# A change to a kernel

A Trainium2 kernel in raw Bass. Each change is traced through the code before it is run; then its result is given, and at the end why.

## The inputs

From the reference program:

~~~python
kernel_name = 'mk_seq_preln_d1_jaxref_r4_7fe4c6'
~~~

The reference program's inputs, by name, type and shape:

~~~text
L0_attn_x: float32 [2, 4096, 256]
L0_attn_ln1_g: float32 [256]
L0_attn_ln1_b: float32 [256]
L0_attn_wq: float32 [256, 256]
L0_attn_wk: float32 [256, 256]
L0_attn_wv: float32 [256, 256]
L0_attn_wo: float32 [256, 256]
L0_attn_ln2_g: float32 [256]
L0_attn_ln2_b: float32 [256]
L0_attn_w1: float32 [256, 1024]
L0_attn_w2: float32 [1024, 256]
L0_ffn_CB: float32 [256, 256]
L0_ffn_SCB: float32 [256]
L0_ffn_bias: float32 [256]
~~~

## The kernel

This version passes the check below. Parts that the changes do not touch are left out, as marked.

~~~python
from contextlib import ExitStack
import concourse.bass as bass
from concourse import mybir
F32 = mybir.dt.float32
F32R = mybir.dt.float32r
I8 = mybir.dt.int8
I32 = mybir.dt.int32
ALU = mybir.AluOpType
ACT = mybir.ActivationFunctionType
AX = mybir.AxisListType
P = 128
D = 256
KT = D // P
FF = 1024
MT = FF // P
HEAD = 16
GH = P // HEAD
CHUNK = 512
TT = CHUNK // P
EPS = 1e-5
STEP = 0.1
KVW = P + 1
NDW = P + GH
SLOTS = 4
def wait(eng, sem, value):
    if isinstance(value, int) and value <= 0:
        return
    eng.wait_ge(sem, value)
def hold(eng, held):
    eng.sem_inc(held, 1)
def build(nc, x, ln1_g, ln1_b, wq, wk, wv, wo, ln2_g, ln2_b, w1, w2, cb, scb, bias, out):
    B, S, _ = x.shape
    CHUNKS = B * S // CHUNK
    PER_SEQ = S // CHUNK
    PAIRS = CHUNKS // 2
    x_v = x.rearrange("b s d -> (b s) d").rearrange("(c p j) d -> c p (j d)", p=P, j=TT)
    out_v = out.rearrange("b s d -> (b s) d").rearrange("(c p j) d -> c p (j d)", p=P, j=TT)
    CE = TT * D
    W1_AT, W2_AT, CB_AT = 0, KT * FF, KT * FF + MT * D
    W2ND = CB_AT + KT * D
    SLICES = PAIRS - 2
    SLICE = W2ND // SLICES
    ctx = ExitStack()
    with ctx:
        def sb(name, shape, dt=F32):
            return ctx.enter_context(nc.sbuf_tensor(name, shape, dt))
        def sem(name):
            return ctx.enter_context(nc.semaphore(name))
        def carve(arena):
            at = [0]
            def take(n):
                at[0] += n
                return arena[:, at[0] - n:at[0]]
            return take
        phi = sb("phi_q", [P, CHUNKS * CE])
        w_hi = sb("w_hi", [P, W2ND], F32R)
        w_lo = sb("w_lo", [P, W2ND], F32R)
# ... lines 58 to 60 left out
        kv = sb("kv_blocks", [P, B * KT * NDW])
        phi_now = sb("phi_q_now", [P, CE])
        ident = sb("ident", [P, P])
        mask = sb("head_mask", [P, P])
# ... lines 65 to 71 left out
        mv1 = [sb(f"mean_var_1{p}", [P, TT * 2]) for p in range(2)]
        mv2 = sb("mean_var_2", [P, TT * 2])
        mv3 = sb("mean_var_3", [P, TT * 2])
        u1 = [sb(f"pow_arg_1{p}", [P, 2 * TT]) for p in range(2)]
        sc1 = [sb(f"scale_shift_1{p}", [P, 4 * TT]) for p in range(2)]
        u2, u3, r2, r3 = (sb(n, [P, TT]) for n in ("pow_arg_2", "pow_arg_3", "rstd_2", "rstd_3"))
        st2 = sb("ln0_scale_shift_now", [P, 2 * TT])
        den = sb("den", [P, 2 * KT * GH])
        rden = sb("rden", [P, 2 * KT * GH])
        table_in, table_out = sb("table_in", [1, 2]), sb("table_out", [1, 2])
        k8 = sb("grid_index", [P, 2, CHUNK], I8)
        h_bias = sb("w1_bias_in_steps", [P, MT])
        f_arena = sb("f32_arena", [P, 6 * CE + 4 * D + SLOTS * (D + KT * KVW) + W2ND])
        r_arena = sb("f32r_arena", [P, 10 * CE], F32R)
        take = carve(f_arena)
        x1 = [take(CE) for _ in range(2)]
        n1 = take(CE)
        a1 = take(CE)
        e_q, relu_q = take(CE), take(CE)
        e_k = [take(D) for _ in range(2)]
        relu_k = [take(D) for _ in range(2)]
        phi_k = [take(D) for _ in range(SLOTS)]
        v_one = [take(KT * KVW) for _ in range(SLOTS)]
        w_raw = take(W2ND)
        take = carve(f_arena)
        x2 = [take(CE) for _ in range(2)]
        take(CE)
        xz, xp, xb, ot = (take(CE) for _ in range(4))
        tf = [take(CHUNK) for _ in range(2)]
        scb_b, bias_b = take(D), take(D)
        take(KT * KVW * SLOTS - 2 * D)
        yb, at_, y2, nt = (take(CE) for _ in range(4))
        take = carve(r_arena)
        n_hi, n_lo = zip(*((take(CE), take(CE)) for _ in range(2)))
        wq_hi, wq_lo = take(KT * D), take(KT * D)
        wkv_hi, wkv_lo = take(KT * 2 * D), take(KT * 2 * D)
        take = carve(r_arena)
        h_hi, h_lo, s_hi, s_lo = (take(CE) for _ in range(4))
        t_hi, t_lo = [take(CHUNK) for _ in range(SLOTS)], [take(CHUNK) for _ in range(SLOTS)]
        s0_hi, s0_lo = take(CE), take(CE)
        def spare(c, n):
            return phi[:, (CHUNKS - 1 - c) * CE:(CHUNKS - 1 - c) * CE + n]
        wq_raw, wkv_raw, wo_raw, cb_raw = spare(3, KT * D), spare(2, KT * 2 * D), spare(1, KT * D), spare(0, KT * D)
        zeros = e_q
        psum = ctx.enter_context(nc.psum_tensor("psum", [P, 8, CHUNK], F32))
        def bank(b):
            return psum[:, b, :]
        TP, QB, PP, KV = 0, 2, 4, 6
        AB, BB, SA, SB2 = 0, 2, 4, 6
        def is_chunk(c, n):
            return isinstance(c, int) and c == n
        def of_chunk(c, usual, first):
            return first if is_chunk(c, 0) else usual
        def within(c):
            return not isinstance(c, int) or c < CHUNKS
        names = """held_pool held_vector kv_zeroed ident_made masks_made half_made cb_turned cb_copied wq_hi_done wkv_hi_done wo_hi_done wq_lo_done
            wkv_lo_done tables_ready w2_half xb_half xp_half bn_half mv_half u_half pow_half n_half turned_half s_hi_half s_lo_half cb_half ot_half out_half
# ... lines 129 to 131 left out
            stats_now y_ready phi_copied num_tile den_plus den_inv attn_tile attn_turned s_hi_a s_lo_a
            o_done y2_ready bn2 mv2_ready u2_ready pow2 n2_ready n2_turned h_bias_turned h_bias_ready h_hi_ready h_lo_ready
            w1_tile grid_ready t_ready t_hi_ready t_lo_v t_lo_p w2_tile xz_ready xp_ready bn3 mv3_ready u3_ready
            pow3 n3_ready n3_turned s_hi_c s_lo_c cb_done ot_ready xb_ready out_ready scb_scaled""".split()
        s = {n: sem(n) for n in names}
        loaded = {n: sem("loaded_" + n) for n in "wq wk wv wo cb w1 w2 ln scb bias".split()}
# ... lines 138 to 140 left out
        def fm(a):
            return a.rearrange("p (k n) -> p k n", k=KT)
        def tm(a):
            return a.rearrange("p (j d) -> p j d", j=TT)
        def splits(it):
            return not isinstance(it, int) or it < SLICES
        def half_tm(a, h):
            return a[:, h * (CE // 2):(h + 1) * (CE // 2)]
        def half_fm(a, h):
            return fm(a)[:, :, h * (CHUNK // 2):(h + 1) * (CHUNK // 2)]
        def chunk(a, c, n=CE):
            return a[:, bass.ds(c * n, n)]
        block = ctx.enter_context(nc.Block())
# ... lines 154 to 169 left out
            def load(c, p):
                sp.dma_start(x2[p], x_v[bass.ds(c, 1)].rearrange("a p n -> (a p) n")).then_inc(x2_loaded[p], 16)
            def store(c):
                sp.wait_ge(s["out_ready"], c + 2)
                sp.dma_start(out_v[bass.ds(c, 1)].rearrange("a p n -> (a p) n"), xb).then_inc(stored, 16)
# ... lines 175 to 198 left out
        def _(g):
# ... lines 200 to 204 left out
            def power1(c, p):
                var = mv1[p][:, 1:2 * TT:2]
                wait(g, s["mv1_ready"], c + 1)
                hold(g, s["held_pool"])
                nc.gpsimd.tensor_scalar(u1[p][:, 0:TT], var, 1.0, EPS, ALU.mult, ALU.add)
                nc.gpsimd.tensor_scalar(u1[p][:, TT:2 * TT], var, 1.0 + EPS, EPS * EPS, ALU.mult, ALU.add).then_inc(s["u1_ready"], 1)
                g.wait_ge(s["u1_ready"], c + 1)
                if p == 0 and isinstance(c, int) and c == 0:
                    g.wait_ge(s["half_made"], 1)
                nc.gpsimd.tensor_tensor(sc1[p][:, 0:2 * TT], u1[p][:, :], minus_half[:, :], ALU.pow).then_inc(s["pow1"], 1)
            def low1(c, p):
                wait(g, s["hi1"], c + 1)
                wait(g, s["q_ready"], c)
                nc.gpsimd.tensor_tensor(n_lo[p], a1, n_hi[p].bitcast(F32), ALU.subtract).then_inc(s["lo1"], 1)
# ... lines 219 to 234 left out
            nc.gpsimd.tensor_tensor(wo_lo[:, :], wo_raw, wo_hi[:, :].bitcast(F32), ALU.subtract).then_inc(s["wo_lo_done"], 1)
            def power(c, u, r, mv, ready, arg, done):
                wait(g, s[ready], c + 1)
                hold(g, s["held_pool"])
                nc.gpsimd.tensor_scalar(u[:, :], mv[:, 1:2 * TT:2], 1.0, EPS, ALU.mult, ALU.add).then_inc(s[arg], 1)
                g.wait_ge(s[arg], c + 1)
                nc.gpsimd.tensor_tensor(r[:, :], u[:, :], minus_half[:, 0:TT], ALU.pow).then_inc(s[done], 1)
            def first_norm(c, p, turn):
                wait(g, s["y_ready"], c)
                hold(g, s["held_pool"])
                nc.gpsimd.tensor_copy(st2[:, :], chunk(stats_all, c, 2 * TT)).then_inc(s["stats_now"], 1)
                g.wait_ge(s["stats_now"], c + 1)
                g.wait_ge(x2_loaded[p], turn * 16 + 16)
                wait(g, s["y2_ready"], c)
                hold(g, s["held_pool"])
                for j in range(TT):
                    i = nc.gpsimd.tensor_scalar(tm(yb)[:, j], tm(x2[p])[:, j], st2[:, j:j + 1], st2[:, TT + j:TT + j + 1],
                                                ALU.mult, ALU.add)
                i.then_inc(s["y_ready"], 1)
            def mlp_low(c, m):
                n = c * (MT // 2) + m // 2
                wait(g, s["t_hi_ready"], c * MT + (m + 1))
                nc.gpsimd.tensor_tensor(t_lo[m % SLOTS], tf[m % 2], t_hi[m % SLOTS].bitcast(F32), ALU.subtract).then_inc(s["t_lo_p"], 1)
            def body(i, p, turn, prv, main, nxt, nn):
                if main:
                    mlp_low(i, 0)
                if prv:
                    power(i - 1, u3, r3, mv3, "mv3_ready", "u3_ready", "pow3")
                if main:
                    wait(g, s["xp_ready"], i)
                    g.wait_ge(s["y2_ready"], i + 1)
                    nc.gpsimd.tensor_tensor(xz, x2[p], y2, ALU.add).then_inc(s["xz_ready"], 1)
                    mlp_low(i, 2)
                if nxt:
                    power(i + 1, u2, r2, mv2, "mv2_ready", "u2_ready", "pow2")
                if main:
                    mlp_low(i, 4)
                if nn:
                    first_norm(i + 2, p, turn + 1)
                if main:
                    mlp_low(i, 6)
                if prv:
                    wait(g, stored, i * 16)
                    nc.gpsimd.tensor_tensor(tm(xb), tm(xp), bias_b.unsqueeze(1).to_broadcast([P, TT, D]),
                                            ALU.add).then_inc(s["xb_ready"], 1)
                if prv:
                    g.wait_ge(s["ot_ready"], i + 2)
                    g.wait_ge(s["xb_ready"], i + 2)
                    nc.gpsimd.tensor_tensor(xb, ot, xb, ALU.add).then_inc(s["out_ready"], 1)
# ... lines 284 to 312 left out
            for h in range(2):
                g.wait_ge(s["mv_half"], h + 1)
                nc.gpsimd.tensor_scalar(u3[:, 2 * h:2 * h + 2], mv3[:, 4 * h + 1:4 * h + 4:2], 1.0, EPS, ALU.mult, ALU.add).then_inc(s["u_half"], 1)
                g.wait_ge(s["u_half"], h + 1)
                nc.gpsimd.tensor_tensor(r3[:, 2 * h:2 * h + 2], u3[:, 2 * h:2 * h + 2], minus_half[:, 0:2], ALU.pow).then_inc(s["pow_half"], 1)
            g.wait_ge(stored, CHUNKS * 16)
            for h in range(2):
                nc.gpsimd.tensor_tensor(half_tm(xb, h).rearrange("p (j d) -> p j d", j=TT // 2),
                                        half_tm(xp, h).rearrange("p (j d) -> p j d", j=TT // 2),
                                        bias_b.unsqueeze(1).to_broadcast([P, TT // 2, D]), ALU.add).then_inc(s["xb_half"], 1)
        @block.scalar
        def _(a):
            act = nc.scalar.activation
            a.dma_start(wkv_raw.rearrange("p (k n) -> p k n", k=KT)[:, :, 0:D], wk.rearrange("(k p) n -> p k n", p=P)).then_inc(loaded["wk"], 16)
            a.dma_start(wkv_raw.rearrange("p (k n) -> p k n", k=KT)[:, :, D:2 * D], wv.rearrange("(k p) n -> p k n", p=P)).then_inc(loaded["wv"], 16)
            with nc.allow_non_contiguous_dma(reason="256 gains and biases, once"):
                for n, v in enumerate((ln1_g, ln1_b, ln2_g, ln2_b)):
                    a.dma_start(lnp[:, n * KT:(n + 1) * KT], v.rearrange("(k p) -> p k", p=P)).then_inc(loaded["ln"], 16)
# ... lines 331 to 342 left out
            a.wait_ge(loaded["ln"], 4 * 16)
            def gain(c, ready, src_bank, dst, row, done):
                wait(a, s[ready], c + 1)
                for k in range(KT):
                    i = act(fm(dst)[:, k], bank(src_bank + k), ACT.Identity,
                            scale=lnp[:, 2 * row * KT + k:2 * row * KT + k + 1],
                            bias=lnp[:, (2 * row + 1) * KT + k:(2 * row + 1) * KT + k + 1])
                i.then_inc(s[done], 1)
            def gain1(c):
                wait(a, s["hi1"], c)
                wait(a, s["lo1"], c)
                gain(c, "n1_turned", TP, a1, 0, "a1_ready")
# ... lines 355 to 362 left out
            def k_tile(c, j):
                t = c * TT + j
                pb = bank(PP + j % 2)
                a.wait_ge(s["kv_tile"], t + 1)
                a.wait_ge(s["phi_k_done"], t + (SLOTS - 1))
                act(e_k[j % 2], pb[:, 0:D], ACT.Exp)
                act(relu_k[j % 2], pb[:, 0:D], ACT.Relu).then_inc(s["exp_k"], 1)
                a.wait_ge(s["kv_done"], t + 1)
                act(v_one[j].rearrange("p (k n) -> p k n", k=KT)[:, :, 0:P],
                    pb[:, D:2 * D].rearrange("p (k n) -> p k n", k=KT), ACT.Copy).then_inc(s["kv_tile_read"], 1)
            def q_chunk(c):
                a.wait_ge(s["q_ready"], c + 2)
                wait(a, s["phi_q_ready"], c + 1)
                act(e_q, psum[:, QB:QB + KT, :].rearrange("p k n -> p (k n)"), ACT.Exp)
                act(relu_q, psum[:, QB:QB + KT, :].rearrange("p k n -> p (k n)"), ACT.Relu).then_inc(s["q_exp"], 1)
            def copy_phi(c):
                wait(a, s["num_tile"], c * TT)
                act(phi_now[:, :], chunk(phi, c), ACT.Copy).then_inc(s["phi_copied"], 1)
            def high(c, turned, b, done):
                b = of_chunk(c, b, AB)
                dst = s0_hi if done == "s_hi_a" and is_chunk(c, 0) else s_hi
                a.wait_ge(s[turned], c + 1)
                for k in range(KT):
                    act(fm(dst)[:, k], bank(b + k), ACT.Copy).then_inc(s[done], 1)
            def high_h(c):
                b = of_chunk(c, SB2, AB)
                a.wait_ge(s["n2_turned"], c + 1)
                wait(a, s["w1_tile"], c * MT)
                for k in range(KT):
                    act(fm(h_hi)[:, k], bank(b + k), ACT.Copy,
                        scale=lnp[:, 2 * KT + k:2 * KT + k + 1]).then_inc(s["h_hi_ready"], 1)
            def pair(it):
                if splits(it):
                    act(w_hi[:, bass.ds(it * SLICE, SLICE)], w_raw[:, bass.ds(it * SLICE, SLICE)], ACT.Copy).then_inc(s["w_hi_done"], 1)
                for p in range(2):
# ... lines 398 to 408 left out
                    if is_chunk(c, CHUNKS - 3):
                        high(0, "attn_turned", SB2, "s_hi_a")
                    if is_chunk(c, CHUNKS - 1):
                        high_h(0)
# ... lines 413 to 419 left out
            a.wait_ge(s["h_bias_ready"], 1)
            def quantise(c, m):
                a.wait_ge(s["w1_tile"], c * MT + (m + 1))
                act(k8[:, m % 2], bank(AB + m % 2), ACT.Identity, scale=1.0 / STEP,
                    bias=h_bias[:, m:m + 1]).then_inc(s["grid_ready"], 1)
            def gelu(c, m):
                n = c * MT + m
                a.wait_ge(s["grid_ready"], n + 3)
                wait(a, s["t_lo_p" if m % 2 == 0 else "t_lo_v"], c * (MT // 2) + m // 2)
                act(tf[m % 2], k8[:, m % 2], ACT.Gelu_apprx_tanh, scale=STEP)
                a.wait_ge(s["w2_tile"], n + 1)
                act(t_hi[m % SLOTS], k8[:, m % 2], ACT.Gelu_apprx_tanh, scale=STEP).then_inc(s["t_hi_ready"], 1)
            def mlp(c, m):
                quantise(c, m)
                gelu(c, m)
            def body(i, prv, main, nxt, nn, o_before_c):
                if main:
                    mlp(i, 0)
                    quantise(i, 1)
                if nxt:
                    wait(a, s["cb_done"], i + 1)
                    high(i + 1, "attn_turned", SB2, "s_hi_a")
                if main:
                    gelu(i, 1)
                    mlp(i, 2)
                    mlp(i, 3)
                if nn:
                    copy_phi(i + 2)
                if main:
                    quantise(i, 4)
                if prv:
                    a.wait_ge(s["o_done"], o_before_c)
                    high(i - 1, "n3_turned", SA, "s_hi_c")
                if main:
                    gelu(i, 4)
                    mlp(i, 5)
                    mlp(i, 6)
                if nxt:
                    high_h(i + 1)
                if main:
                    mlp(i, 7)
            body(0, False, True, True, True, 0)
            with a.Fori(1, CHUNKS - 2) as i:
                body(i, True, True, True, True, i + 2)
            body(CHUNKS - 2, True, True, True, False, CHUNKS)
            body(CHUNKS - 1, True, True, False, False, CHUNKS)
            a.wait_ge(s["cb_done"], CHUNKS + 1)
            for h in range(2):
                a.wait_ge(s["turned_half"], h + 1)
                act(half_fm(s_hi, h), bank(SA + h).rearrange("p (k n) -> p k n", k=KT), ACT.Copy).then_inc(s["s_hi_half"], 1)
        @block.vector
        def _(v):
            ve = nc.vector
            ve.memset(table_in[:, :], 0.0).then_inc(s["tables_ready"], 1)
            ve.memset(zeros[:, 0:KT * KVW], 0.0).then_inc(s["kv_zeroed"], 1)
            for t in v_one:
                i = ve.memset(t.rearrange("p (k n) -> p k n", k=KT)[:, :, P:KVW], 1.0)
            i.then_inc(s["ones_made"], 1)
            v.sem_inc(s["phi_k_done"], SLOTS)
            v.sem_inc(s["ot_ready"], 2)
            v.sem_inc(s["phi_q_ready"], 1)
            def stats(c, src, scratch, mv, first, done):
                sums(src, scratch, first)
                mean_var(c, scratch, mv, first, done)
            def sums(src, scratch, first):
                for j in range(TT):
                    i = ve.bn_stats(scratch[:, 6 * j:6 * j + 6], tm(src)[:, j])
                i.then_inc(s[first], 1)
            def mean_var(c, scratch, mv, first, done):
                v.wait_ge(s[first], c + 1)
                hold(v, s["held_vector"])
                for j in range(TT):
                    i = ve.bn_aggr(mv[:, 2 * j:2 * j + 2], scratch[:, 6 * j:6 * j + 6])
                i.then_inc(s[done], 1)
            def stats1(c, p, turn):
                v.wait_ge(x1_loaded[p], 16 * (turn + 1))
                stats(c, x1[p], bn, mv1[p], "bn1", "mv1_ready")
            def norm1(c, p):
# ... lines 498 to 507 left out
                for j in range(TT):
                    i = ve.tensor_scalar(tm(n1)[:, j], tm(x1[p])[:, j], sc1[p][:, TT + j:TT + j + 1],
                                         sc1[p][:, 3 * TT + j:3 * TT + j + 1], ALU.mult, ALU.add)
                i.then_inc(s["n1_ready"], 1)
            def high1(c, p):
                v.wait_ge(s["a1_ready"], c + 1)
                wait(v, s["q_ready"], c)
                ve.tensor_copy(n_hi[p], a1).then_inc(s["hi1"], 1)
            def phi_key(c, j):
                t = c * TT + j
                v.wait_ge(s["exp_k"], t + 1)
                v.wait_ge(s["kv_done"], t + 1)
                ve.scalar_tensor_tensor(out=phi_k[j], in0=e_k[j % 2], scalar=1.0, in1=relu_k[j % 2],
                                        op0=ALU.min, op1=ALU.add).then_inc(s["phi_k_done"], 1)
            def phi_query(c):
                v.wait_ge(s["q_exp"], c + 2)
                ve.scalar_tensor_tensor(out=chunk(phi, c), in0=e_q, scalar=1.0, in1=relu_q,
                                        op0=ALU.min, op1=ALU.add).then_inc(s["phi_q_ready"], 1)
            def flag_column(first, n, col):
                ve.tensor_reduce(flag_cols[:, col:col + 1], flag_cols[:, first:first + n], AX.X, ALU.max).then_inc(s["flag_max"], 1)
            def flag_value(b, turns, done):
                v.wait_ge(s["flag_turned"], turns)
                ve.tensor_reduce(flags[0:1, turns - 1:turns], psum[0:1, b, 0:P], AX.X, ALU.max).then_inc(s[done], 1)
            stats1(0, 0, 0)
            v.wait_ge(s["wq_hi_done"], 1)
# ... lines 533 to 548 left out
            def finalize(seq):
                v.wait_ge(s["kv_done"], SLOTS + (seq + 1) * PER_SEQ * TT)
                src = bank(KV + seq)[:, 0:KT * KVW].rearrange("p (k n) -> p k n", k=KT)
                blocks = kv[:, seq * KT * NDW:(seq + 1) * KT * NDW].rearrange("p (k n) -> p k n", k=KT)
                ve.tensor_tensor(blocks[:, :, 0:P], src[:, :, 0:P], mask[:, :].unsqueeze(1).to_broadcast([P, KT, P]), ALU.mult)
                for k in range(KT):
                    i = ve.tensor_scalar(blocks[:, k, P:NDW], mask8[:, :], src[:, k, P:KVW], None, ALU.mult)
                i.then_inc(s["kv_ready"], 1)
            def attend(c, half):
                n = c * 2 + half
                b = of_chunk(c, SA, AB)
                src = [bank(b + r)[:, 0:KT * NDW].rearrange("p (k n) -> p k n", k=KT) for r in range(2)]
                dens = psum[:, b:b + 2, 0:KT * NDW].rearrange("p b (k n) -> p b k n", k=KT)[:, :, :, P:NDW]
                v.wait_ge(s["num_tile"], n * 2 + 2)
                ve.tensor_scalar(den[:, :].rearrange("p (b k h) -> p b k h", b=2, k=KT), dens, 1e-6, None,
                                 ALU.add).then_inc(s["den_plus"], 1)
                v.wait_ge(s["den_plus"], n + 1)
                ve.reciprocal(rden[:, :], den[:, :]).then_inc(s["den_inv"], 1)
                v.wait_ge(s["den_inv"], n + 1)
                wait(v, s["attn_turned"], c)
                for r in range(2):
                    ve.tensor_tensor(tm(at_)[:, 2 * half + r].rearrange("p (k h e) -> p k h e", k=KT, h=GH),
                                     src[r][:, :, 0:P].rearrange("p k (h e) -> p k h e", h=GH),
                                     rden[:, r * 2 * GH:(r + 1) * 2 * GH].rearrange("p (k h) -> p k h", k=KT)
                                     .unsqueeze(3).to_broadcast([P, KT, GH, HEAD]),
                                     ALU.mult).then_inc(s["attn_tile"], 1)
            def normalise(c, src, mv, r, powered, done):
                v.wait_ge(s[powered], c + 1)
                for j in range(TT):
                    i = ve.tensor_scalar(tm(nt)[:, j], tm(src)[:, j], mv[:, 2 * j:2 * j + 1], r[:, j:j + 1],
                                         ALU.subtract, ALU.mult)
                i.then_inc(s[done], 1)
            def two(b):
                return psum[:, b:b + 2, :].rearrange("p k n -> p (k n)")
            def mlp_low(c, m):
                v.wait_ge(s["t_hi_ready"], c * MT + (m + 1))
                ve.tensor_tensor(t_lo[m % SLOTS], tf[m % 2], t_hi[m % SLOTS].bitcast(F32), ALU.subtract).then_inc(s["t_lo_v"], 1)
            def low(c, b, ready, done):
                hi_, lo_ = (s0_hi, s0_lo) if done == "s_lo_a" and is_chunk(c, 0) else (s_hi, s_lo)
                for k in range(KT):
                    v.wait_ge(s[ready], c * KT + (k + 1))
                    ve.tensor_tensor(fm(lo_)[:, k], bank(b + k), fm(hi_)[:, k].bitcast(F32), ALU.subtract).then_inc(s[done], 1)
            def attn_low(c):
                low(c, of_chunk(c, SB2, AB), "s_hi_a", "s_lo_a")
            def first_residual(c):
                v.wait_ge(s["o_done"], c + 1)
                v.wait_ge(s["y_ready"], c + 1)
                wait(v, s["xz_ready"], c)
                ve.tensor_tensor(y2, two(of_chunk(c, SB2, AB)), yb, ALU.add).then_inc(s["y2_ready"], 1)
                v.wait_ge(s["y2_ready"], c + 1)
                stats(c, y2, bn, mv2, "bn2", "mv2_ready")
            def norm2(c):
                v.wait_ge(s["mv2_ready"], c + 1)
                normalise(c, y2, mv2, r2, "pow2", "n2_ready")
            def low_h(c):
                b = of_chunk(c, SB2, AB)
                for k in range(KT):
                    v.wait_ge(s["h_hi_ready"], c * KT + (k + 1))
                    ve.scalar_tensor_tensor(out=fm(h_lo)[:, k], in0=bank(b + k), scalar=lnp[:, 2 * KT + k:2 * KT + k + 1],
                                            in1=fm(h_hi)[:, k].bitcast(F32), op0=ALU.mult,
                                            op1=ALU.subtract).then_inc(s["h_lo_ready"], 1)
            def body(i, prv, main, nxt, nn):
                if prv:
                    c = i - 1
                    v.wait_ge(s["w2_tile"], c * MT + (MT + SLOTS))
                    v.wait_ge(s["xz_ready"], c + 1)
                    v.wait_ge(s["xb_ready"], i + 1)
                    ve.tensor_tensor(xp, two(BB), xz, ALU.add).then_inc(s["xp_ready"], 1)
                    v.wait_ge(s["xp_ready"], c + 1)
                    sums(xp, bn_b, "bn3")
                if nxt:
                    attn_low(i + 1)
                if prv:
                    mean_var(i - 1, bn_b, mv3, "bn3", "mv3_ready")
                if main:
                    mlp_low(i, 1)
                if prv:
                    v.wait_ge(s["mv3_ready"], i)
                    normalise(i - 1, xp, mv3, r3, "pow3", "n3_ready")
                if main:
                    mlp_low(i, 3)
                if nxt:
                    first_residual(i + 1)
                if prv:
                    low(i - 1, SA, "s_hi_c", "s_lo_c")
                if nxt:
                    norm2(i + 1)
                if prv:
                    v.wait_ge(s["cb_done"], i + 2)
                    wait(v, s["out_ready"], i)
                    ve.tensor_tensor(tm(ot), two(SA).rearrange("p (j d) -> p j d", j=TT),
                                     scb_b.unsqueeze(1).to_broadcast([P, TT, D]), ALU.mult).then_inc(s["ot_ready"], 1)
                if main:
                    mlp_low(i, 5)
                if nxt:
                    low_h(i + 1)
                if nn:
                    attend(i + 2, 0)
                if main:
                    mlp_low(i, 7)
                if nn:
                    attend(i + 2, 1)
            def pair(it):
                for p in range(2):
                    c = it * 2 + p
                    phi_key(c, 0)
                    if is_chunk(c, CHUNKS - 1):
                        norm2(0)
                    if within(c + 1):
                        high1(c + 1, 1 - p)
                    phi_key(c, 1)
                    if p == 0 and splits(it):
                        cols = bass.ds(it * SLICE, SLICE)
                        v.wait_ge(s["w_hi_done"], it + 1)
                        ve.tensor_tensor(w_lo[:, cols], w_raw[:, cols], w_hi[:, cols].bitcast(F32),
                                         ALU.subtract).then_inc(s["w_lo_done"], 1)
                    phi_key(c, 2)
                    phi_key(c, 3)
                    if is_chunk(c, CHUNKS - 4):
                        attend(0, 0)
                    if within(c + 2):
                        norm1(c + 2, p)
                    if is_chunk(c, CHUNKS - 4):
                        attend(0, 1)
                        phi_query(c)
                    if within(c + 3):
                        stats1(c + 3, 1 - p, it + (1 + p))
                    if p == 1 and splits(it):
                        v.wait_ge(s["w_lo_done"], it + 1)
                        ve.tensor_reduce(flag_cols[:, bass.ds(it + 2, 1)], w_lo[:, bass.ds(it * SLICE, SLICE)].bitcast(F32),
# ... lines 679 to 684 left out
                    if is_chunk(c, CHUNKS - 1):
                        low_h(0)
                        attend(1, 0)
                        attend(1, 1)
                        finalize(1)
                    if not is_chunk(c, CHUNKS - 4):
                        phi_query(c)
            after_seq0 = PER_SEQ // 2 + 1
# ... lines 693 to 710 left out
            for h in range(2):
                v.wait_ge(s["w2_half"], h + 1)
                ve.tensor_tensor(half_tm(xp, h), bank(BB + h), half_tm(xz, h), ALU.add).then_inc(s["xp_half"], 1)
                v.wait_ge(s["xp_half"], h + 1)
                for j in (2 * h, 2 * h + 1):
                    i = ve.bn_stats(bn_b[:, 6 * j:6 * j + 6], tm(xp)[:, j])
                i.then_inc(s["bn_half"], 1)
                v.wait_ge(s["bn_half"], h + 1)
                for j in (2 * h, 2 * h + 1):
                    i = ve.bn_aggr(mv3[:, 2 * j:2 * j + 2], bn_b[:, 6 * j:6 * j + 6])
                i.then_inc(s["mv_half"], 1)
            for h in range(2):
                v.wait_ge(s["pow_half"], h + 1)
                for j in (2 * h, 2 * h + 1):
                    i = ve.tensor_scalar(tm(nt)[:, j], tm(xp)[:, j], mv3[:, 2 * j:2 * j + 1], r3[:, j:j + 1],
                                         ALU.subtract, ALU.mult)
                i.then_inc(s["n_half"], 1)
# ... lines 728 to 732 left out
            for h in range(2):
                v.wait_ge(s["cb_half"], h + 1)
                ve.tensor_tensor(half_tm(ot, h).rearrange("p (j d) -> p j d", j=TT // 2),
                                 bank(AB + h).rearrange("p (j d) -> p j d", j=TT // 2),
                                 scb_b.unsqueeze(1).to_broadcast([P, TT // 2, D]), ALU.mult).then_inc(s["ot_half"], 1)
                v.wait_ge(s["ot_half"], h + 1)
# ... lines 739 to 741 left out
        def _(pe):
            def mm(out_, lhs, rhs, start, stop=True):
                return nc.tensor.matmul(out_, lhs, rhs, start=start, stop=stop, skip_group_check=True)
            def keep_warm(b, n):
                for _ in range(n):
                    mm(bank(b)[:, 0:P], ident[:, :], ident[:, :], start=True)
            def products(out_, terms, start):
                for n, (lhs, rhs) in enumerate(terms):
                    i = mm(out_, lhs, rhs, start=(start and n == 0), stop=(n == len(terms) - 1))
                return i
            def turn(src, b, done):
                for k in range(KT):
                    for j in range(TT):
                        i = nc.tensor.transpose(bank(b + k)[:, j * P:(j + 1) * P], tm(src)[:, j, k * P:(k + 1) * P], ident[:, :])
                i.then_inc(s[done], 1)
            def turn1(c):
                pe.wait_ge(s["n1_ready"], c + 1)
                wait(pe, s["a1_ready"], c)
                if is_chunk(c, CHUNKS - 2):
                    pe.wait_ge(s["attn_tile"], TT)
                if is_chunk(c, CHUNKS - 1):
                    pe.wait_ge(s["s_lo_a"], KT)
                turn(n1, TP, "n1_turned")
            wqh, wql, wkvh, wkvl = (fm(w) for w in (wq_hi, wq_lo, wkv_hi, wkv_lo))
            woh, wol = fm(wo_hi[:, :]), fm(wo_lo[:, :])
# ... lines 767 to 782 left out
            def phase1(exact):
                def kv_tile(c, p, j):
# ... lines 785 to 794 left out
                    for k in range(KT):
                        part = slice(D, 2 * D) if exact else slice(0, 2 * D)
                        mm(o[:, part], h[:, k], wkvl[:, k, part], start=False, stop=False)
                    for k in range(KT):
                        i = mm(o, l[:, k], wkvh[:, k], start=False, stop=(k == KT - 1))
                    i.then_inc(s["kv_tile"], 1)
                def gather(c, seq, j):
                    t = c * TT + j
                    pe.wait_ge(s["phi_k_done"], t + (1 + SLOTS))
                    pe.wait_ge(s["kv_tile_read"], t + 3)
                    for k in range(KT):
                        i = mm(bank(KV + seq)[:, k * KVW:(k + 1) * KVW], phi_k[j][:, k * P:(k + 1) * P],
                               v_one[j][:, k * KVW:(k + 1) * KVW], start=False)
                    i.then_inc(s["kv_done"], 1)
                def query(c, p):
                    wait(pe, s["q_exp"], c + 1)
                    for m in range(KT):
                        cols = slice(m * P, (m + 1) * P)
                        terms = []
                        for k in range(KT):
                            h, l = fm(n_hi[p])[:, k], fm(n_lo[p])[:, k]
                            terms += [(wqh[:, k, cols], h), (wqh[:, k, cols], l)]
                            if not exact:
                                terms.append((wql[:, k, cols], h))
                        i = products(bank(QB + m), terms, True)
                    i.then_inc(s["q_ready"], 1)
                def pair(it, seq):
                    for p in range(2):
# ... lines 823 to 831 left out
                        if is_chunk(c, CHUNKS - 4):
                            pe.wait_ge(s["a1_ready"], c + 2)
                            pe.wait_ge(s["kv_ready"], 1)
                            attention(0, 0, 0)
                        if is_chunk(c, CHUNKS - 3):
                            pe.wait_ge(s["a1_ready"], c + 2)
# ... lines 838 to 842 left out
                        if is_chunk(c, CHUNKS - 1):
                            turn2(0)
                        query(c, p)
                        if is_chunk(c, CHUNKS - 1):
                            pe.wait_ge(s["kv_tile_read"], CHUNKS * TT + 2)
                            attention(1, 0, 0)
                        gather(c, seq, 2)
                        gather(c, seq, 3)
                        if is_chunk(c, CHUNKS - 4):
                            attention(0, 0, 1)
                            pe.wait_ge(s["flag_max"], 2)
                            turn_flag(3 + SLICES, KV)
                        if is_chunk(c, CHUNKS - 1):
                            attention(1, 0, 1)
                for seq in range(B):
                    first, end = seq * PER_SEQ // 2, (seq + 1) * PER_SEQ // 2
                    with pe.Fori(first, end - 2 if seq == B - 1 else end) as it:
                        pair(it, seq)
                pair(PAIRS - 2, B - 1)
                pair(PAIRS - 1, B - 1)
            def attention(c, seq, half):
                b = of_chunk(c, SA, AB)
                if half == 0:
                    pe.wait_ge(s["phi_copied"], c + 1)
                    wait(pe, s["ot_ready"], c)
                for r in range(2):
                    j = 2 * half + r
                    if half == 1:
                        pe.wait_ge(s["attn_tile"], c * TT + (r + 1))
                    for k in range(KT):
                        cols = slice((seq * KT + k) * NDW, (seq * KT + k + 1) * NDW)
                        i = mm(bank(b + r)[:, k * NDW:(k + 1) * NDW], fm(phi_now[:, :])[:, k, j * P:(j + 1) * P], kv[:, cols], start=True)
                    i.then_inc(s["num_tile"], 1)
            def turn_attention(c):
                pe.wait_ge(s["attn_tile"], c * TT + TT)
                if is_chunk(c, 1):
                    pe.wait_ge(s["kv_ready"], B)
                wait(pe, s["h_lo_ready"], c * KT)
                turn(at_, of_chunk(c, SB2, AB), "attn_turned")
            def rows(b, hi, lo, wh, wl, narrow):
                for j in range(TT):
                    terms = []
                    for k in range(KT):
                        h, l = fm(hi)[:, k, j * P:(j + 1) * P], fm(lo)[:, k, j * P:(j + 1) * P]
                        terms += [(h, wh[:, k]), (l, wh[:, k])]
                        if narrow:
                            terms.append((h, wl[:, k]))
                    i = products(bank(b + j // 2)[:, (j % 2) * D:(j % 2 + 1) * D], terms, True)
                return i
            def attention_out(c):
                pe.wait_ge(s["s_hi_a"], c * KT + KT)
                pe.wait_ge(s["s_lo_a"], c * KT + KT)
                rows(of_chunk(c, SB2, AB), of_chunk(c, s_hi, s0_hi), of_chunk(c, s_lo, s0_lo), woh, wol, True).then_inc(s["o_done"], 1)
            def turn2(c):
                pe.wait_ge(s["n2_ready"], c + 1)
                pe.wait_ge(s["y2_ready"], c + 1)
                turn(nt, of_chunk(c, SB2, AB), "n2_turned")
            def phase2(exact):
                def weight_terms(hi, lo, wh, wl):
                    terms = [(hi, wh), (lo, wh)]
                    return terms if exact else terms + [(hi, wl)]
                def up(c, m):
                    if m == 0:
                        pe.wait_ge(s["h_hi_ready"], c * KT + KT)
                        pe.wait_ge(s["h_lo_ready"], c * KT + KT)
                    pe.wait_ge(s["grid_ready"], c * MT + (m + 1))
                    cols = slice(m * P, (m + 1) * P)
                    terms = []
                    for k in range(KT):
                        h, l = fm(h_hi)[:, k], fm(h_lo)[:, k]
                        terms += [(w1h[:, k, cols], h), (w1h[:, k, cols], l)]
                        if not exact:
                            terms.append((w1l[:, k, cols], h))
                    products(bank(AB + m % 2), terms, True).then_inc(s["w1_tile"], 1)
                def down(c, m):
                    if m == 0:
                        wait(pe, s["xp_ready"], c)
                    pe.wait_ge(s["t_hi_ready"], c * MT + (m + 1))
                    pe.wait_ge(s["t_lo_p" if m % 2 == 0 else "t_lo_v"], c * (MT // 2) + (m // 2 + 1))
                    for j in range(TT):
                        h, l = (t[m % SLOTS][:, j * P:(j + 1) * P] for t in (t_hi, t_lo))
                        i = products(bank(BB + j // 2)[:, (j % 2) * D:(j % 2 + 1) * D],
                                     weight_terms(h, l, w2h[:, m], w2l[:, m]), m == 0 and j % 2 == 0)
                        if is_chunk(c, CHUNKS - 1) and m == MT - 1 and j % 2 == 1:
                            i.then_inc(s["w2_half"], 1)
                    if not (is_chunk(c, CHUNKS - 1) and m == MT - 1):
                        i.then_inc(s["w2_tile"], 1)
                def body(i, prv, main, nxt, attend_seq, attended):
                    if main:
                        up(i, 0)
                        up(i, 1)
                    if nxt:
                        turn_attention(i + 1)
                    if main:
                        up(i, 2)
                        up(i, 3)
                        down(i, 0)
                    if nxt:
                        attention_out(i + 1)
                    if main:
                        down(i, 1)
                        up(i, 4)
                    if prv:
                        pe.wait_ge(s["n3_ready"], i)
                        pe.wait_ge(s["attn_tile"], attended)
                        turn(nt, SA, "n3_turned")
                    if main:
                        down(i, 2)
                        up(i, 5)
                        down(i, 3)
                        up(i, 6)
                    if prv:
                        pe.wait_ge(s["s_hi_c"], i * KT)
                        pe.wait_ge(s["s_lo_c"], i * KT)
                        rows(SA, s_hi, s_lo, cbh, cbl, not exact).then_inc(s["cb_done"], 1)
                    if nxt and prv:
                        turn2(i + 1)
                        up(i, 7)
                        down(i, 4)
                        if attend_seq is not None:
                            attention(i + 2, attend_seq, 0)
                    elif nxt:
                        attention(i + 2, attend_seq, 0)
                        up(i, 7)
                        turn2(i + 1)
                        down(i, 4)
                    else:
                        up(i, 7)
                        down(i, 4)
                    down(i, 5)
                    down(i, 6)
                    if attend_seq is not None:
                        attention(i + 2, attend_seq, 1)
                    down(i, 7)
                body(0, False, True, True, 0, 0)
                with pe.Fori(1, PER_SEQ - 2) as i:
                    body(i, True, True, True, 0, i * TT + 2 * TT)
                with pe.Fori(PER_SEQ - 2, CHUNKS - 2) as i:
                    body(i, True, True, True, 1, i * TT + 2 * TT)
                body(CHUNKS - 2, True, True, True, None, CHUNKS * TT)
                body(CHUNKS - 1, True, True, False, None, CHUNKS * TT)
                keep_warm(SB2, 16)
                pe.wait_ge(s["ot_ready"], CHUNKS + 1)
                for h in range(2):
                    pe.wait_ge(s["n_half"], h + 1)
                    for k in range(KT):
                        for r in range(2):
                            i = nc.tensor.transpose(bank(SA + h)[:, k * D + r * P:k * D + (r + 1) * P],
                                                    tm(nt)[:, 2 * h + r, k * P:(k + 1) * P], ident[:, :])
                    i.then_inc(s["turned_half"], 1)
                pe.wait_ge(s["grid_ready"], CHUNKS * MT + 2)
                for h in range(2):
                    pe.wait_ge(s["s_lo_half"], h + 1)
                    for r in range(2):
                        terms = []
                        for k in range(KT):
                            hi, lo = (half_fm(a, h)[:, k, r * P:(r + 1) * P] for a in (s_hi, s_lo))
                            terms += weight_terms(hi, lo, cbh[:, k], cbl[:, k])
                        i = products(bank(AB + h)[:, r * D:(r + 1) * D], terms, True)
                    i.then_inc(s["cb_half"], 1)
            pe.wait_ge(s["kv_zeroed"], 1)
            for b in range(B):
                mm(bank(KV + b)[:, 0:KT * KVW], zeros[:, 0:P], zeros[:, 0:KT * KVW], start=True)
            def turn_flag(col, b):
                nc.tensor.transpose(bank(b)[0:1, 0:P], flag_cols[:, col:col + 1], ident[:, :]).then_inc(s["flag_turned"], 1)
            pe.wait_ge(s["flag_max"], 1)
            turn_flag(2 + SLICES, QB)
            def project_bias():
                pe.wait_ge(loaded["ln"], 4 * 16)
                pe.wait_ge(loaded["w1"], 16)
                w1 = w_raw[:, W1_AT:W2_AT].rearrange("p (k n) -> p k n", k=KT)
                for m in range(MT):
                    i = products(bank(PP + 1)[:, m:m + 1],
                                 [(w1[:, k, m * P:(m + 1) * P], lnp[:, 3 * KT + k:3 * KT + k + 1]) for k in range(KT)], True)
                i.then_inc(s["h_bias_turned"], 1)
# ... lines 1018 to 1033 left out
_INS = ['L0_attn_x', 'L0_attn_ln1_g', 'L0_attn_ln1_b', 'L0_attn_wq', 'L0_attn_wk', 'L0_attn_wv', 'L0_attn_wo',
        'L0_attn_ln2_g', 'L0_attn_ln2_b', 'L0_attn_w1', 'L0_attn_w2', 'L0_ffn_CB', 'L0_ffn_SCB', 'L0_ffn_bias']
def kernel(**inputs):
# ... lines 1037 to 1042 left out
    for name in _INS:
        a = _np.ascontiguousarray(inputs[name])
        arrays[f"in_{name}_dram"] = a
        args.append(nc.dram_tensor(f"in_{name}_dram", a.shape, _mybir.dt.from_np(a.dtype), kind="ExternalInput").ap())
    shape = inputs['L0_attn_x'].shape
    args.append(nc.dram_tensor("out_0_dram", shape, _mybir.dt.float32, kind="ExternalOutput").ap())
# ... lines 1049 to 1052 left out
~~~

## The check

Each version is built for the chip and then run in the instruction-level simulator with its race detector on. The run must end, and the outputs must be finite and agree with the reference within bounds. A version can fail by a data race, a semaphore race, a deadlock, NaN or inf, wrong values, a read of memory that it has not written, or a refusal by the build. The simulator fills memory that was never written with NaN and refuses most reads of bytes that still belong to an earlier tile.

## Change 1, to the kernel above

~~~diff
--- before.py
+++ after.py
@@ -446,18 +446,19 @@
                 if nn:
                     copy_phi(i + 2)
                 if main:
-                    quantise(i, 4)
+                    mlp(i, 4)
+                    quantise(i, 5)
                 if prv:
                     a.wait_ge(s["o_done"], o_before_c)
                     high(i - 1, "n3_turned", SA, "s_hi_c")
                 if main:
-                    gelu(i, 4)
-                    mlp(i, 5)
+                    gelu(i, 5)
                     mlp(i, 6)
+                    quantise(i, 7)
                 if nxt:
                     high_h(i + 1)
                 if main:
-                    mlp(i, 7)
+                    gelu(i, 7)
             body(0, False, True, True, True, 0)
             with a.Fori(1, CHUNKS - 2) as i:
                 body(i, True, True, True, True, i + 2)
@@ -629,21 +630,20 @@
                     mlp_low(i, 3)
                 if nxt:
                     first_residual(i + 1)
+                    norm2(i + 1)
                 if prv:
                     low(i - 1, SA, "s_hi_c", "s_lo_c")
-                if nxt:
-                    norm2(i + 1)
+                if main:
+                    mlp_low(i, 5)
                 if prv:
                     v.wait_ge(s["cb_done"], i + 2)
                     wait(v, s["out_ready"], i)
                     ve.tensor_tensor(tm(ot), two(SA).rearrange("p (j d) -> p j d", j=TT),
                                      scb_b.unsqueeze(1).to_broadcast([P, TT, D]), ALU.mult).then_inc(s["ot_ready"], 1)
-                if main:
-                    mlp_low(i, 5)
+                if nn:
+                    attend(i + 2, 0)
                 if nxt:
                     low_h(i + 1)
-                if nn:
-                    attend(i + 2, 0)
                 if main:
                     mlp_low(i, 7)
                 if nn:
@@ -942,33 +942,25 @@
                     if main:
                         down(i, 1)
                         up(i, 4)
+                        down(i, 2)
+                        up(i, 5)
                     if prv:
                         pe.wait_ge(s["n3_ready"], i)
                         pe.wait_ge(s["attn_tile"], attended)
                         turn(nt, SA, "n3_turned")
                     if main:
-                        down(i, 2)
-                        up(i, 5)
                         down(i, 3)
                         up(i, 6)
+                        down(i, 4)
                     if prv:
                         pe.wait_ge(s["s_hi_c"], i * KT)
                         pe.wait_ge(s["s_lo_c"], i * KT)
                         rows(SA, s_hi, s_lo, cbh, cbl, not exact).then_inc(s["cb_done"], 1)
-                    if nxt and prv:
+                    up(i, 7)
+                    if attend_seq is not None:
+                        attention(i + 2, attend_seq, 0)
+                    if nxt:
                         turn2(i + 1)
-                        up(i, 7)
-                        down(i, 4)
-                        if attend_seq is not None:
-                            attention(i + 2, attend_seq, 0)
-                    elif nxt:
-                        attention(i + 2, attend_seq, 0)
-                        up(i, 7)
-                        turn2(i + 1)
-                        down(i, 4)
-                    else:
-                        up(i, 7)
-                        down(i, 4)
                     down(i, 5)
                     down(i, 6)
                     if attend_seq is not None:
~~~

### Trace

1. The diff, in order.
 - ACT body: `quantise(4)` becomes `mlp(4)` plus `quantise(5)` ahead of the `n3_turned` copy. After it come `gelu(5)`, `mlp(6)`, `quantise(7)`, `high_h`, `gelu(7)`. Touches `k8`, `tf`, `t_hi`, banks 0-1, `grid_ready`, `t_hi_ready`, `w1_tile`, `w2_tile`.
 - Vector body: `norm2(i + 1)` moves ahead of `low(i - 1, SA, ...)`. Touches `nt`, `n2_ready`, `pow2`, `s_hi_c`.
 - Vector body: `mlp_low(i, 5)` moves ahead of the `cb_done` wait, and `attend(i + 2, 0)` ahead of `low_h(i + 1)`. Touches `t_lo[1]`, `ot`, `at_`, `h_lo`.
 - PE body: `down(2)`, `up(5)` move ahead of the n3 turn. `down(4)` goes ahead of the `cb` rows. One tail replaces three: `up(7)`, `attention(i+2, ., 0)`, `turn2(i+1)`. Touches banks 0-7.

2. ACT, `k8` and the grid counts. `gelu(n)` waits `grid_ready >= n + 3`, and `up(n)` waits `n + 1`. The offset of 2 comes from a left-out line. It agrees with `pe.wait_ge(s["grid_ready"], CHUNKS * MT + 2)` at the end. At i=0: `up(5)` needs 6, so quantises 0..3 are done; bank 1 was last read by `quantise(3)`. `up(7)` needs 8, so quantise 5 is done. `quantise(7)` writes `k8[1]` after `gelu(5)`'s reads: between them `gelu(6)` waits `grid_ready >= n + 3`, which includes `quantise(6)`, issued after those reads. `gelu(5)` with n=5 waits 8 = 2 + 6, which includes `quantise(5)`. Counts hold.

3. Slots of `t_hi` and `t_lo`. `gelu(m)` waits `w2_tile >= n + 1`. The vector's `c * MT + (MT + SLOTS)` implies an offset of 4, so `gelu(4)` needs one down, `down(0)`, the last reader of slot 0. `gelu(7)` needs four downs, through `down(3)`. `tf[1]` for `gelu(5)` is guarded by `t_lo_v >= 4c + 2`, i.e. `mlp_low` 1 and 3. These are unchanged by the moves.

4. Can the new order lock up? Middle body i:
 - PE `up(5)` needs `down(2)` issued, hence `gelu(2)` and the Pool's `mlp_low(2)`; both come early.
 - The n3 turn needs `n3_ready >= i`, given before the vector's `mlp_low(3)`, and `attn_tile >= 4i + 8`, given in the previous body.
 - `down(3)` needs vector `mlp_low(3)`, which only needs `gelu(3)`.
 - `down(4)` needs Pool `mlp_low(4)`, behind `power(i + 1, ...)`, behind `mv2_ready`, behind `o_done` from `attention_out`, which PE has already issued.
 - The `cb` rows need `s_lo_c` from `low`, now behind `norm2`, which needs `pow2`; the Pool gives it without PE's later work.
 - `attention(i+2, ., 0)` needs `ot_ready >= i + 2`, and the vector gives it before `attend`.
 - `turn2` needs `n2_ready`, given earlier. `high_h` needs `n2_turned` and `w1_tile >= 8(i+1)`; `up(7)` precedes both. `low_h` follows `attend(i+2, 0)`, whose tiles precede `turn2` on PE. `gelu(7)` follows `high_h` and needs `down(3)`.
 No cycle is found. In body 0 the same chain holds without the prv parts. In body CHUNKS-1 neither `attention` nor `turn2` is issued.

5. Swap of `attend(i + 2, 0)` and `low_h`. `attend` reads banks 4-5 after `num_tile`, and writes `at_` after `attn_turned >= i + 2`, the turn of chunk i+1. `low_h` reads banks 6-7 after `h_hi_ready`. PE's `attention` overwrites banks 4-5 only after `ot_ready`, which rides on the vector's read of `two(SA)`. Half 1 waits on `attn_tile` of half 0 per bank. This closes.

6. `h_hi` against `up(7)`. `high_h(i+1)` waits `wait(a, s["w1_tile"], c * MT)` with c = i+1, so `up(i,7)` has finished reading. `turn2` writes banks 6-7 after `pe.wait_ge(s["y2_ready"], c + 1)`, which covers the vector's read in `first_residual`. Both close.

7. `norm2` and the buffer `nt`. `normalise` writes `tm(nt)[:, j]` in both uses. At i=1 the vector runs `normalise(0, xp, mv3, r3, "pow3", "n3_ready")`, writing `nt` for n3. PE reads it in `turn(nt, SA, "n3_turned")`. Then `norm2(2)` writes the same `nt`. What orders the PE read before that write?
 In the old order `low(0, SA, "s_hi_c", "s_lo_c")` stood between. It waits `s_hi_c >= 1` and 2; ACT raises those only after `a.wait_ge(s[turned], c + 1)` on `n3_turned`. That wait proved the turn complete. Now `norm2(2)` stands before it.

8. Could another wait carry the order? At i=1, the vector before `norm2(2)`:
 - `mlp_low(1, 3)`: `t_hi_ready >= 12`, from `gelu(3)`, which ACT issues before its n3 copy.
 - `first_residual(2)`: `o_done >= 3`, from `attention_out(2)`, which PE issues before `down(1)`, `up(4)`, `down(2)`, `up(5)` and the turn. `y_ready >= 3` comes from the Pool's `first_norm(2)` in the previous body. `xz_ready >= 2` comes from the Pool's addition, waiting on `xp_ready` and `y2_ready`.
 - `y2_ready`, `bn2`, `mv2_ready`: the vector's own.
 - `pow2 >= 3`: the Pool's `power(2, u2, ...)`, after `mlp_low(1, 2)` and `mv2_ready`; the former needs only `gelu(2)`.
 None depends on `n3_turned`, `s_hi_c` or any PE instruction after `attention_out(2)`. `normalise` itself waits only on `pow2`. So the vector may overwrite `nt` while, or before, PE transposes n3.

9. Is it aggravated elsewhere? The PE hunk pushes the turn later, behind `down(2)` and `up(5)`, so the gap between `o_done` and the turn grows. `up(5)` even waits on `quantise(3)`. Engines are ordered only by semaphores, by the Trainium skill's architecture page. Body 0 has no prv, so the first exposure is i=1; it recurs through i = CHUNKS-2. If the write did land first, PE would turn n2 values as n3 and give wrong output, but the unordered pair itself is reported earlier.

10. Weighing. Counts, slots, banks and the lock-up check close. The remaining fault is the write of `nt` by `norm2(i + 1)`, unordered with PE's n3 turn, on every schedule from body 1. Wrong values would be a later consequence. The forecast is a data race on SBUF buffer `nt`.

Verdict before the run: it fails with a data race (chance of passing: 3 in 100).

### Result

The version failed with a data race.

~~~text
RaceCondition: Single-core race (core 0)
WRITE(f32_arena) without proper synchronization with prior op READ(f32_arena) which is PE instruction #1099, but this WRITE is only synchronized with PE instructions through #1074.
Prior Instruction I-3785 :  PE Matmult wait:S[attn_tile]>=R[PE_tmp_3782] out=[dt.float32@psum_set+2048:[[4096, 128], [1, 128]]] in=[dt.float32@ident_set:[[128, 128], [1, 128]], dt.float32@f32_arena_set+12296:[[13832, 128], [1, 128]]] start_tensor_calc=True stop_tensor_calc=True is_transpose=True tile_size=(128, 128) tile_position=(0, 0) 
Current Instruction I-1764 : DVE TensorScalarPtr wait:S[pow2]>=R[DVE_tmp_1745] out=[dt.float32@f32_arena_set+12296:[[13832, 128], [1, 256]]] in=[dt.float32@f32_arena_set+11272:[[13832, 128], [1, 256]], dt.float32@mean_var_2_set:[[8, 128], [1, 1]], dt.float32@rstd_2_set:[[4, 128], [1, 1]]] op0=AluOpType.subtract reverse0=False op1=AluOpType.mult reverse1=False apply_transpose=False is_tensor_scalar_addr=False is_scalar_tensor_tensor=False is_tensor_tensor_scan=False negate_second_output=False 
~~~

## Trying a fix

Steps 7 and 8 found this fault. Arena column 12296 is `nt`: PE #1099 reads it in the `n3_turned` transpose into bank 4, while the DVE write under `pow2`, `norm2(i + 1)`, is ordered only through PE #1074.

~~~diff
--- before.py
+++ after.py
@@ -631,4 +631,6 @@
                 if nxt:
                     first_residual(i + 1)
+                    if prv:
+                        v.wait_ge(s["n3_turned"], i)
                     norm2(i + 1)
                 if prv:
~~~

Body i's turn of chunk i - 1 is increment i of `n3_turned`, so the wait covers every read of `nt` before `norm2(i + 1)`. The turn needs only `n3_ready`, earlier attention tiles, `down(2)` and `up(5)`, none of which waits for this `norm2`, so no lock-up is expected. The later increments come from PE in order. The remaining risk is a hidden race among the reordered MLP steps or in left-out lines; the recounted counts argue against it. Chance of passing: 88 in 100.

The patched version passed the check.

The run confirms that the patch passes the simulator's check; the patched version was not run on a chip. It cures the fault and adds no more order than needed. It gives up the overlap of `norm2(i + 1)` with PE's n3 turn but keeps it ahead of `low`. In the forecast, "needs only" is too narrow: the turn also queues behind `attention_out(i + 1)`, `down(i, 1)` and `up(i, 4)`. No other printed place needs mending.

## Why change 1 failed

The deciding rule, that engines are ordered only through semaphores, comes from the Trainium skill's architecture page, which calls unsynchronised access to the same memory a real hazard. Before the change, the `s_hi_c` wait inside `low` protected `nt`, because ACT's `high` waits on `n3_turned` first. A chip could transpose n2 values as n3, so it is exposed too (not run).

The trace in hindsight. Steps 7 and 8 decided it, and they hold. The exposure runs from i=1 through CHUNKS-2, and the result shows the pair that step 9 expected to be reported. Steps 2 and 3 inferred from printed waits the initial counts of 2 and 4, which left-out lines set; the patched version passes with those waits unchanged. The lock-up check of step 4 is likewise supported by that pass, although the patched version adds one wait on `n3_turned` to the order it examined.

To carry over. When a block is moved ahead of another on the same engine, list the waits inside the block it passes and check whether one of them was what proved that another engine had finished reading or writing memory that the moved block accesses, here PE's read of `nt`. If no other wait proves it, the moved block needs order of its own, such as a wait, or else a buffer of its own.
